# A change to a kernel

A Trainium2 kernel in raw Bass for eight cores. Each change is traced through the code before it is run; then its result is given, and at the end why.

## The inputs

The reference program's inputs, by name, type and shape, before any split over the cores:

~~~text
dense_ctx: float32 [1024, 16]
ids: int32 [1024, 32]
tbl_0: float32 [12500, 64]
tbl_1: float32 [125000, 64]
tbl_2: float32 [1250, 64]
tbl_3: float32 [125000, 64]
tbl_4: float32 [125000, 64]
tbl_5: float32 [1000, 64]
tbl_6: float32 [1250, 64]
tbl_7: float32 [1000, 64]
tbl_8: float32 [1250, 64]
tbl_9: float32 [1250, 64]
tbl_10: float32 [12500, 64]
tbl_11: float32 [1000, 64]
tbl_12: float32 [1000, 64]
tbl_13: float32 [1000, 64]
tbl_14: float32 [12500, 64]
tbl_15: float32 [1250, 64]
tbl_16: float32 [12500, 64]
tbl_17: float32 [1250, 64]
tbl_18: float32 [1250, 64]
tbl_19: float32 [1250, 64]
tbl_20: float32 [1250, 64]
tbl_21: float32 [12500, 64]
tbl_22: float32 [12500, 64]
tbl_23: float32 [1000, 64]
tbl_24: float32 [1000, 64]
tbl_25: float32 [12500, 64]
tbl_26: float32 [1000, 64]
tbl_27: float32 [1000, 64]
tbl_28: float32 [1000, 64]
tbl_29: float32 [1250, 64]
tbl_30: float32 [1250, 64]
tbl_31: float32 [1000, 64]
W_top1: float32 [208, 512]
b_top1: float32 [512]
W_top2: float32 [512, 256]
b_top2: float32 [256]
W_top3: float32 [256, 1]
L0_rec_w0: float32 [128, 1024]
L0_rec_b0: float32 [128]
L0_rec_w1: float32 [128, 2048]
L0_rec_b1: float32 [128]
~~~

## The kernel

This version passes the check below. Lines that stand in the diff are not repeated here, as marked.

~~~python
from contextlib import ExitStack
import numpy as np
import concourse.bass as bass
from concourse import mybir
F32 = mybir.dt.float32
F32R = mybir.dt.float32r
I32 = mybir.dt.int32
ALU = mybir.AluOpType
ACT = mybir.ActivationFunctionType
AXIS = mybir.AxisListType
CORES = 8
P = 128
FIELDS = 32
DIM = 64
HID = 64
DIRECT = 64
OUT = HID + DIRECT
N = 512
SPT = N // DIM
HALF = FIELDS // 2
GATHERS = FIELDS * SPT // P
X_ROWS = 2 * FIELDS
GROUPS = P // FIELDS
RIGHTS = FIELDS // GROUPS
UNIT = RIGHTS // 2
LEFTS = HID // FIELDS
PLAIN = (0, 0)
SPLIT = ((0, UNIT), (1, 0), (1, UNIT))
NSPLIT = len(SPLIT)
LEFT0_STEP = 4
X_SLOTS = 3
# ... lines 32 to 53 stand in the diff
    with ExitStack() as ctx:
        def sb(name, shape, dt=F32):
            return ctx.enter_context(nc.sbuf_tensor(name, shape, dt))
        def ps(name, shape):
            return ctx.enter_context(nc.psum_tensor(name, shape, F32))
        def sem(name):
            return ctx.enter_context(nc.semaphore(name))
        id_base = sb("id_base", [P, GATHERS * TILES + GATHERS], I32)
        table_rows = sb("table_rows", [P, GATHERS * TILES], I32)
        rows = sb("rows", [P, TILES, GATHERS, DIM])
        xrot = sb("xrot", [P, X_SLOTS, RIGHTS, N])
        xoth = sb("xoth", [P, OTHER_SLOTS, N])
# ... lines 66 to 71 stand in the diff
        zps = sb("zps", [P, STACK_SLOTS, N], F32R)
        zp = sb("zp", [P, UNIT, N])
        z = sb("z", [P, NSPLIT, UNIT, N])
        zh = sb("zh", [P, NSPLIT, UNIT, N], F32R)
        zl = sb("zl", [P, NSPLIT, UNIT, N], F32R)
        sum_low = sb("sum_low", [P, S])
        sum_high = sb("sum_high", [P, S])
        w0 = sb("w0", [P, KINDS, OUT])
        wp = sb("wp", [P, PAIR_TILES, OUT], F32R)
        w1p = sb("w1p", [P, UNIT, OUT])
        w1h = sb("w1h", [P, NSPLIT, UNIT, OUT], F32R)
        w1l = sb("w1l", [P, NSPLIT, UNIT, OUT], F32R)
        cols = sb("cols", [P, columns.shape[1]])
# ... lines 85 to 94 stand in the diff
        bias0 = cols[:, 0:1]
        bias1 = cols[:, 1:2]
        biasA = cols[:, 2:2 + M1]
        biasB = cols[:, 2 + M1:2 + M1 + M2]
        wC = cols[:, 2 + M1 + M2:2 + M1 + 2 * M2]
        y0 = ps("y0", [P, N])
        other = ps("other", [P, N])
        y1 = ps("y1", [P, 2, N])
        left = ps("left", [P, 2, LEFTS, N])
        topA = left[:, :, :, :].rearrange("p s l n -> p (s l) n")
        ids_in = sem("ids_in")
        rows_known = sem("rows_known")
        gathered = [sem(f"gathered{t}") for t in range(TILES)]
        x_written = [sem(f"x_written{t}") for t in range(TILES)]
        w0_in = sem("w0_in")
        cols_in = sem("cols_in")
# ... lines 111 to 121 stand in the diff
        other_ready = sem("other_ready")
        alone_in = [sem(f"alone_in{t}") for t in range(ALONE)]
        alone_made = sem("alone_made")
        set_in = sem("set_in")
        set_made = sem("set_made")
        set_high = sem("set_high")
        set_low = sem("set_low")
        stack_in = [sem(f"stack_in{s}") for s in range(STACK_SLOTS)]
        left_ready = [sem(f"left_ready{i}") for i in range(LEFTS)]
        z0_made = sem("z0_made")
        plain_made = sem("plain_made")
        z_made = [sem(f"z_made{i}") for i in range(NSPLIT)]
        z_high = [sem(f"z_high{i}") for i in range(NSPLIT)]
        z_low = [sem(f"z_low{i}") for i in range(NSPLIT)]
        l0_done = sem("l0_done")
        plain_done = sem("plain_done")
        high_done = [sem(f"high_done{i}") for i in range(NSPLIT)]
        low_done = [sem(f"low_done{i}") for i in range(NSPLIT)]
        direct_relu = sem("direct_relu")
        direct_summed = sem("direct_summed")
        last_relu = sem("last_relu")
        last_summed = sem("last_summed")
        hA_mm = sem("hA_mm")
        hA_ready = [sem(f"hA_ready{e}") for e in range(2)]
        hB_mm = sem("hB_mm")
        hB_ready = sem("hB_ready")
        y_mm = sem("y_mm")
        y_ready = sem("y_ready")
        y_out = sem("y_out")
        X_LOADS = GROUPS * 16
        OTHER_LOADS = GROUPS * 16
        STACK_LOADS = 3 * 16
        LEFT_PARTS = (2, 4)
        LAST = TILES - 1
        block = ctx.enter_context(nc.Block())
        def at_least(eng, s, value):
            if value > 0:
                eng.wait_ge(s, value)
        def view(ap, offset, dims):
            return bass.AP(ap.tensor, ap.offset + offset, [list(ap.ap[0])] + [list(d) for d in dims])
        def x_rows(t, row, dims):
# ... lines 163 to 168 stand in the diff
        def load_other(eng, t):
            for g in range(GROUPS):
                eng.dma_start(xoth[FIELDS * g:FIELDS * (g + 1), t % OTHER_SLOTS, :],
                              x_rows(t, LEFT0_STEP * g, [[N, FIELDS], [1, N]])).then_inc(other_in[t % OTHER_SLOTS], 16)
        @block.gpsimd
        def _(pool):
            pool.wait_ge(ids_in, 16)
            nc.gpsimd.tensor_tensor(
                table_rows[:].rearrange("p (t g) -> p t g", g=GATHERS),
                id_base[:, 0:GATHERS * TILES].rearrange("p (t g) -> p t g", g=GATHERS),
                view(id_base[:], GATHERS * TILES, [[0, TILES], [1, GATHERS]]),
                ALU.add).then_inc(rows_known, 1)
            pool.wait_ge(rows_known, 1)
            def gather(t, g):
                n = GATHERS * t + g
                pool.indirect_dma_start(
                    out=rows[:, t, g, :], out_offset=None, in_=table,
                    in_offset=bass.IndirectOffsetOnAxis(ap=table_rows[:, n:n + 1], axis=0),
                ).then_inc(gathered[t], 16)
            def low1(i, t):
                pool.wait_ge(z_high[i], t + 1)
                at_least(pool, low_done[i], t)
                nc.gpsimd.tensor_tensor(zl[:, i, :, :], z[:, i, :, :], zh[:, i, :, :].bitcast(F32),
                                        ALU.subtract).then_inc(z_low[i], 1)
            for t in range(EARLY_GATHERS):
                for g in range(GATHERS):
                    gather(t, g)
            for t in range(TILES):
                low1(0, t)
                if t + EARLY_GATHERS < TILES:
                    gather(t + EARLY_GATHERS, 0)
                if t < LAST:
                    low1(1, t)
                if t + EARLY_GATHERS < TILES:
                    gather(t + EARLY_GATHERS, 1)
                if t < LAST - 1:
                    low1(2, t)
        @block.sync
        def _(sp):
            sp.dma_start(id_base[:], ids).then_inc(ids_in, 16)
            def load_x(t, halves):
                s = t % X_SLOTS
                for h in halves:
                    for g in range(GROUPS):
                        src = x_rows(t, RIGHTS * g + UNIT * h, [[N, FIELDS], [1, UNIT * N]])
# ... lines 214 to 223 stand in the diff
                    both = [[N, HALF], [X_ROWS * N, PAIR_TILES], [1, N]]
                    sp.dma_start(xlow[g:g + PAIR_ROWS, :], x_rows(PAIR_TILES * n, 0, both)).then_inc(set_in, 16)
                    sp.dma_start(xhigh[g:g + PAIR_ROWS, :], x_rows(PAIR_TILES * n, HALF, both)).then_inc(set_in, 16)
            def stack_pair(n):
                k = next(k for k, s in enumerate(SETS) if n in s)
                g = PAIR_ROWS * SETS[k].index(n)
                s = n % STACK_SLOTS
                sp.wait_ge(set_high, k + 1)
                sp.wait_ge(set_low, k + 1)
                if n > SETS[0][0] + 1:
                    sp.wait_ge(l0_done, PAIR_TILES * (n - 1))
                for part, source in enumerate((zqh, zqh, zql)):
                    sp.dma_start(zps[PAIR_ROWS * part:PAIR_ROWS * (part + 1), s, :].bitcast(F32),
# ... lines 237 to 274 stand in the diff
                    sp.wait_ge(x_written[u], 32)
                    sp.wait_ge(other_ready, u - OTHER_SLOTS + 1)
                    load_other(sp, u)
                    sp.wait_ge(z_made[NSPLIT - 1], t + 1)
                    load_x(u, range(2))
                if t + 1 in SET_AT:
                    k = SET_AT.index(t + 1)
# ... lines 282 to 288 stand in the diff
                        sp.wait_ge(x_written[u], 32)
                    sp.dma_start(sum_low[DIRECT:LOW, :], dense).then_inc(top_in, 16)
                    sp.dma_start(wA[0:LOW, 0, :], W_top1[0:LOW, :]).then_inc(top_in, 16)
                    sp.dma_start(wA[:, 1, :], W_top1[LOW:LOW + OUT, :]).then_inc(top_in, 16)
                    sp.dma_start(wB, W_top2.rearrange("(m p) n -> p m n", p=P)).then_inc(top_in, 16)
            sp.wait_ge(y_ready, 1)
            sp.dma_start(out.rearrange("b a -> a b"), yrow[0:1, :]).then_inc(y_out, 16)
# ... lines 296 to 310 stand in the diff
                nc.scalar.activation(other[:], xoth[:, t % OTHER_SLOTS, :], ACT.Copy).then_inc(other_ready, 1)
            def hidden_out(t, i):
                act.wait_ge(l0_done, t + 1)
                at_least(act, z_made[0 if i == 0 else NSPLIT - 1], t - 1)
                pieces = ((0, 0, HID), (HID, 0, HID)) if i == 0 else tuple(
                    (FIELDS * g, FIELDS * (1 - g % 2), FIELDS) for g in range(GROUPS))
                for dst, h, n in pieces:
                    nc.scalar.activation(left[dst:dst + n, t % 2, i, :], y0[DIRECT + h:DIRECT + h + n, :], ACT.Relu,
                                         bias=bias0[DIRECT + h:DIRECT + h + n, :]).then_inc(left_ready[i], 1)
            def direct_out(t):
                act.wait_ge(l0_done, t + 1)
                nc.scalar.activation(y0[0:DIRECT, :], y0[0:DIRECT, :], ACT.Relu,
                                     bias=bias0[0:DIRECT, :]).then_inc(direct_relu, 1)
            def last_out(t):
                act.wait_ge(low_done[NSPLIT - 1], t + 1)
                nc.scalar.activation(y1[:, t % 2, :], y1[:, t % 2, :], ACT.Relu, bias=bias1).then_inc(last_relu, 1)
            def round1(i, t):
                act.wait_ge(z_made[i], t + 1)
                at_least(act, high_done[i], t)
                at_least(act, z_low[i], t)
                nc.scalar.activation(zh[:, i, :, :], z[:, i, :, :], ACT.Copy).then_inc(z_high[i], 1)
            def round_set(k):
# ... lines 333 to 367 stand in the diff
                nc.scalar.activation(hA[:, m, :], topA[:, m, 0:S], ACT.Relu,
                                     bias=biasA[:, m:m + 1]).then_inc(hA_ready[0], 1)
            for m in range(M2):
                act.wait_ge(hB_mm, m + 1)
                nc.scalar.activation(hB[:, m, :], (y0 if m else other)[:, 0:S], ACT.Relu,
                                     bias=biasB[:, m:m + 1]).then_inc(hB_ready, 1)
            act.wait_ge(y_mm, 1)
# ... lines 375 to 408 stand in the diff
                nc.vector.tensor_tensor(zq[mine, :], xlow[mine, :], xhigh[mine, :], ALU.mult).then_inc(set_made, 1)
            def low_set(k):
# ... lines 411 to 417 stand in the diff
                                        ALU.subtract).then_inc(set_low, 1)
            def operands(unit, t):
# ... lines 420 to 431 stand in the diff
                nc.vector.tensor_tensor(z[:, i, :, :], hidden, x, ALU.mult).then_inc(z_made[i], 1)
            def low1(i, t):
                dve.wait_ge(z_high[i], t + 1)
                at_least(dve, low_done[i], t)
                nc.vector.tensor_tensor(zl[:, i, :, :], z[:, i, :, :], zh[:, i, :, :].bitcast(F32),
                                        ALU.subtract).then_inc(z_low[i], 1)
            def sum_direct(t):
                dve.wait_ge(direct_relu, t + 1)
                nc.vector.reduce_sum(sum_low[0:DIRECT, t * SPT:(t + 1) * SPT],
                                     y0[0:DIRECT, :].rearrange("p (a d) -> p a d", d=DIM),
                                     axis=AXIS.X).then_inc(direct_summed, 1)
            def sum_last(t):
                dve.wait_ge(last_relu, t + 1)
# ... lines 445 to 461 stand in the diff
                if t in SET_AT:
                    products_set(SET_AT.index(t))
# ... lines 464 to 469 stand in the diff
            low1(1, LAST)
            low1(2, LAST)
            sum_last(LAST)
            for m in range(1, M1, 2):
                dve.wait_ge(hA_mm, m + 1)
                nc.vector.tensor_scalar(hA[:, m, :], topA[:, m, 0:S], biasA[:, m:m + 1], 0.0, op0=ALU.add,
                                        op1=ALU.max).then_inc(hA_ready[1], 1)
        @block.tensor
        def _(pe):
            def layer0(t):
                if t:
                    for i in range(LEFTS):
                        pe.wait_ge(left_ready[i], t * LEFT_PARTS[i])
                    pe.wait_ge(direct_summed, t)
                for j in range(UNIT):
                    pe.wait_ge(z0_made, 2 * t + j * 2 // UNIT + 1)
                    nc.tensor.matmul(y0[:], w0[:, j, :], z0[:, j, :], start=(j == 0), stop=False)
# ... lines 487 to 503 stand in the diff
                pe.wait_ge(z_high[i], t + 1)
                for j in range(UNIT):
                    for w in (w1h, w1l):
                        mm = nc.tensor.matmul(y1[:, t % 2, :], w[:, i, j, :], zh[:, i, j, :], start=False, stop=False)
                mm.then_inc(high_done[i], 1)
            def layer1_low(i, t):
                pe.wait_ge(z_low[i], t + 1)
                for j in range(UNIT):
# ... lines 512 to 535 stand in the diff
                    pe.wait_ge(top_in, 4 * 16)
                    pe.wait_ge(direct_summed, TILES)
                    pe.wait_ge(z_made[NSPLIT - 1], TILES)
                    for m in range(M1):
# ... lines 540 to 547 stand in the diff
            for m in range(M1):
                nc.tensor.matmul(topA[:, m, 0:S], wA[:, 1, m * P:(m + 1) * P], sum_high[:], start=False,
                                 stop=True).then_inc(hA_mm, 1)
            for a in range(M1):
                pe.wait_ge(hA_ready[a % 2], a // 2 + 1)
                for m in range(M2):
                    mm = nc.tensor.matmul((y0 if m else other)[:, 0:S], wB[:, a, m * P:(m + 1) * P], hA[:, a, :],
                                          start=(a == 0), stop=(a == M1 - 1))
                    if a == M1 - 1:
                        mm.then_inc(hB_mm, 1)
            for m in range(M2):
                pe.wait_ge(hB_ready, m + 1)
                mm = nc.tensor.matmul(y1[0:1, 0, 0:S], wC[:, m:m + 1], hB[:, m, :],
                                      start=(m == 0), stop=(m == M2 - 1))
            mm.then_inc(y_mm, 1)
def pair_fields():
    g, q = (a.reshape(P, 1) for a in np.unravel_index(np.arange(P), (GROUPS, FIELDS)))
    j = np.arange(UNIT).reshape(1, UNIT)
    left = np.broadcast_to((LEFT0_STEP * g + q) % FIELDS, (P, UNIT))
# ... lines 567 to 575 stand in the diff
    from concourse.bass_utils import run_bass_kernel_spmd
    a = {name: np.asarray(value) for name, value in inputs.items()}
    ids, dense = a["ids"], a["dense_ctx"]
    B = ids.shape[0]
    S = B // CORES
    TILES = S // SPT
    tables = [a[f"tbl_{f}"] for f in range(FIELDS)]
    table = np.concatenate(tables, axis=0)
    starts = np.cumsum([0] + [t.shape[0] for t in tables[:-1]]).astype(np.int32)
    base = np.repeat(starts.reshape(GATHERS, HALF), SPT, axis=1).T
    def direct_first(w):
        return np.concatenate([w[HID:], w[:HID]], axis=0)
# ... lines 588 to 594 stand in the diff
    units = [w1[FIELDS * ((g + i) % LEFTS) + q, (RIGHTS * g + first + j + q) % FIELDS] for i, first in (PLAIN,) + SPLIT]
    w1_blocks = np.ascontiguousarray(np.stack(units, axis=1))
    W1 = a["W_top1"]
    W_top1 = np.concatenate([W1[:DIRECT], W1[DIRECT + OUT:], W1[DIRECT:DIRECT + OUT]], axis=0)
    W_top2 = np.ascontiguousarray(a["W_top2"])
    columns = np.concatenate([direct_first(a["L0_rec_b0"]).reshape(P, 1), a["L0_rec_b1"].reshape(P, 1),
                              a["b_top1"].reshape(-1, P).T, a["b_top2"].reshape(-1, P).T,
                              a["W_top3"].reshape(-1, P).T], axis=1)
    columns = np.ascontiguousarray(columns)
    maps = []
    for core in range(CORES):
# ... lines 606 to 619 stand in the diff
~~~

## The check

Each version is built for the chip and then run in the instruction-level simulator with its race detector on. The run must end, and the outputs must be finite and agree with the reference within bounds. A version can fail by a data race, a semaphore race, a deadlock, NaN or inf, wrong values, a read of memory that it has not written, or a refusal by the build. The simulator fills memory that was never written with NaN and refuses most reads of bytes that still belong to an earlier tile. The race detector takes semaphore waits and drains, with what follows from them, as order. Queue order serves between TensorE's matmuls and transposes, except in the row-tile case below; on another engine it does not order a compute instruction's write after an earlier compute instruction's read, whatever the distance. It also counts as data races, when nothing orders them, two engines on one PSUM bank and 32-partition quadrant, reads included; two matmuls from different row tiles of one tiling mode into one bank and quadrant; and two Pool instructions in which different Q7 cores both read or both write the same 16 partitions, the cores being counted from each operand's start partition. A wait on an engine's compute instruction covers its earlier compute instructions. Most reads of SBUF or PSUM bytes last written under another tensor's name are refused, padding included.

## Change 1, to the kernel above

~~~diff
--- before.py
+++ after.py
@@ -32,22 +32,25 @@
 OTHER_SLOTS = 2
 STACK_SLOTS = 2
 PAIR_TILES = 2
-ALONE = PAIR_TILES
-SETS = ((1, 2, 3), (4, 5), (6, 7))
-SET_AT = (0, 5, 9)
+ALONE = 2 * PAIR_TILES
+SETS = ((2, 3, 4), (5, 6, 7))
+SET_AT = (2, 8)
 PAIR_ROWS = HALF * PAIR_TILES
 STACK = 3 * PAIR_ROWS
 EARLY_GATHERS = 10
 EARLY_WRITES = 8
-WARM_BEFORE, WARM_BETWEEN = 7, 14
-def build(nc, ids, table, w0_pairs, w1_blocks, W_top1, W_top2, columns, dense, out):
+KIND_ALONE = UNIT
+KIND_STACK = UNIT + 1
+FIRST_KINDS = UNIT + 1
+KINDS = FIRST_KINDS + PAIR_TILES
+WARM_BEFORE, WARM_BETWEEN = 7, 2
+def build(nc, ids, table, w0_pairs, w0_stacks, w1_blocks, W_top1, W_top2, columns, dense, out):
     S = dense.shape[1]
     DENSE = dense.shape[0]
     TILES = S // SPT
     H1, H2 = W_top1.shape[1], W_top2.shape[1]
     M1, M2 = H1 // P, H2 // P
     LOW = DIRECT + DENSE
-    KINDS = UNIT + PAIR_TILES + 1
     assert FIELDS * 2 == HID == DIM and HALF * SPT == P and TILES % PAIR_TILES == 0
     assert M1 == 2 * LEFTS and M2 == 2 and LOW <= P and TILES > EARLY_GATHERS > EARLY_WRITES
     x_dram = nc.dram_tensor("x_rows", (TILES, X_ROWS, N), F32, kind="Internal").ap()
@@ -66,6 +69,7 @@
         xlow = sb("xlow", [P, N])
         xhigh = sb("xhigh", [P, N])
         z0 = sb("z0", [P, UNIT, N])
+        za = sb("za", [P, N])
         zq = sb("zq", [P, N])
         zqh = sb("zqh", [P, N], F32R)
         zql = sb("zql", [P, N], F32R)
@@ -85,10 +89,10 @@
         hA = sb("hA", [P, M1, S])
         hB = sb("hB", [P, M2, S])
         yrow = sb("yrow", [1, S])
-        flat = z[:, :, :, :].rearrange("p i j n -> p (i j n)")
-        PAIRS = KINDS * OUT
-        w0_ab = flat[:, 0:2 * PAIRS].rearrange("p (e k o) -> p e k o", e=2, k=KINDS)
-        w1s = flat[:, 2 * PAIRS:2 * PAIRS + NSPLIT * UNIT * OUT].rearrange("p (i j o) -> p i j o", i=NSPLIT, j=UNIT)
+        flat = z[:, :, :, :].rearrange("p i j n -> p i (j n)")
+        w0_ab = flat[:, 1, 0:2 * FIRST_KINDS * OUT].rearrange("p (e k o) -> p e k o", e=2, k=FIRST_KINDS)
+        w1s = flat[:, 2, 0:NSPLIT * UNIT * OUT].rearrange("p (i j o) -> p i j o", i=NSPLIT, j=UNIT)
+        w0_st = hA[:, :, :].rearrange("p m s -> p (m s)").rearrange("p (e k o) -> p e k o", e=2, k=PAIR_TILES)
         flat_rows = rows[:, :, :, :].rearrange("p t g d -> p (t g d)")
         wA = flat_rows[:, 0:2 * H1].rearrange("p (k n) -> p k n", k=2)
         wB = flat_rows[:, 2 * H1:2 * H1 + M1 * H2].rearrange("p (m n) -> p m n", m=M1)
@@ -111,11 +115,14 @@
         w1_in = sem("w1_in")
         w1p_in = sem("w1p_in")
         top_in = sem("top_in")
+        w0_stack_in = sem("w0_stack_in")
         w0_folded = sem("w0_folded")
+        stack_folded = sem("stack_folded")
         wp_high = sem("wp_high")
         wp_low = sem("wp_low")
         w1_high = sem("w1_high")
         w1_low = sem("w1_low")
+        x_start_in = [sem(f"x_start_in{h}") for h in range(2)]
         x_first_in = [sem(f"x_first_in{s}") for s in range(X_SLOTS)]
         x_second_in = [sem(f"x_second_in{s}") for s in range(X_SLOTS)]
         other_in = [sem(f"other_in{s}") for s in range(OTHER_SLOTS)]
@@ -163,6 +170,15 @@
             return bass.AP(x_dram.tensor, x_dram.offset + (t * X_ROWS + row) * N, [list(d) for d in dims])
         def set_pairs_before(k):
             return sum(len(s) for s in SETS[:k])
+        def first_loads(t):
+            return (t // X_SLOTS + (1 if t % X_SLOTS else 0)) * X_LOADS
+        def second_loads(t):
+            return (t // X_SLOTS + 1) * X_LOADS
+        def load_alone(eng, t):
+            g = FIELDS * t
+            for part, row in ((xlow, 0), (xhigh, HALF)):
+                eng.dma_start(part[g:g + FIELDS, :],
+                              x_rows(t, row, [[N, FIELDS], [1, N]])).then_inc(alone_in[t], 16)
         def write_x(eng, t, copy):
             dst = x_rows(t, copy * FIELDS, [[DIM, P], [HALF * N, GATHERS], [1, DIM]])
             eng.dma_start(dst, rows[:, t, :, :]).then_inc(x_written[t], 16)
@@ -214,10 +230,12 @@
                         sp.dma_start(
                             xrot[FIELDS * g:FIELDS * (g + 1), s, UNIT * h:UNIT * (h + 1), :].rearrange("p j n -> p (j n)"),
                             src).then_inc((x_second_in if h else x_first_in)[s], 16)
-            def load_alone(t):
-                g = FIELDS * t
-                sp.dma_start(xlow[g:g + HALF, :], x_rows(t, 0, [[N, HALF], [1, N]])).then_inc(alone_in[t], 16)
-                sp.dma_start(xhigh[g:g + HALF, :], x_rows(t, HALF, [[N, HALF], [1, N]])).then_inc(alone_in[t], 16)
+            def load_start(h):
+                n = UNIT // 2
+                for g in range(GROUPS):
+                    src = x_rows(0, RIGHTS * g + n * h, [[N, FIELDS], [1, n * N]])
+                    sp.dma_start(xrot[FIELDS * g:FIELDS * (g + 1), 0, n * h:n * (h + 1), :].rearrange("p j n -> p (j n)"),
+                                 src).then_inc(x_start_in[h], 16)
             def load_set(k):
                 for m, n in enumerate(SETS[k]):
                     g = PAIR_ROWS * m
@@ -237,38 +255,39 @@
                                  source[g:g + PAIR_ROWS, :].bitcast(F32)).then_inc(stack_in[s], 16)
             sp.wait_ge(gathered[0], 16 * GATHERS)
             write_x(sp, 0, 0)
+            write_x(sp, 0, 1)
             sp.wait_ge(x_written[0], 32)
-            load_x(0, [0])
-            load_alone(0)
-            sp.wait_ge(gathered[1], 16 * GATHERS)
-            write_x(sp, 1, 0)
-            write_x(sp, 1, 1)
+            load_start(0)
+            load_start(1)
             load_x(0, [1])
             sp.wait_ge(x_written[1], 32)
             load_other(sp, 1)
+            load_alone(sp, 1)
             load_x(1, [0])
-            load_alone(1)
-            load_x(1, [1])
-            for t in range(2, EARLY_WRITES):
+            for t in range(2, 4):
                 sp.wait_ge(gathered[t], 16 * GATHERS)
                 for copy in range(2):
                     write_x(sp, t, copy)
-                if t == 3:
-                    sp.wait_ge(x_written[2], 32)
-                    sp.wait_ge(other_ready, 1)
-                    load_other(sp, 2)
-                    load_x(2, range(2))
-            for t in range(3, EARLY_WRITES):
-                sp.wait_ge(x_written[t], 32)
-            sp.wait_ge(alone_made, ALONE)
-            load_set(0)
+            load_x(1, [1])
+            sp.wait_ge(x_written[2], 32)
+            sp.wait_ge(other_ready, 1)
+            load_other(sp, 2)
+            load_alone(sp, 2)
+            load_x(2, [0])
+            sp.wait_ge(x_written[3], 32)
+            load_alone(sp, 3)
+            load_x(2, [1])
+            for t in range(4, EARLY_WRITES):
+                sp.wait_ge(gathered[t], 16 * GATHERS)
+                for copy in range(2):
+                    write_x(sp, t, copy)
             for t in range(TILES):
                 if t + EARLY_WRITES < TILES:
                     sp.wait_ge(gathered[t + EARLY_WRITES], 16 * GATHERS)
                     for copy in range(2):
                         write_x(sp, t + EARLY_WRITES, copy)
                 n = t // PAIR_TILES + 1
-                if t % PAIR_TILES == 0 and PAIR_TILES * n < TILES:
+                if t % PAIR_TILES == 0 and ALONE <= PAIR_TILES * n < TILES:
                     stack_pair(n)
                 if t + X_SLOTS < TILES:
                     u = t + X_SLOTS
@@ -282,7 +301,10 @@
                     for n in SETS[k]:
                         for u in range(PAIR_TILES * n, PAIR_TILES * (n + 1)):
                             sp.wait_ge(x_written[u], 32)
-                    sp.wait_ge(set_made, k)
+                    if k:
+                        sp.wait_ge(set_made, k)
+                    else:
+                        sp.wait_ge(alone_made, ALONE)
                     load_set(k)
                 if t == TILES - X_SLOTS:
                     for u in range(TILES):
@@ -296,15 +318,6 @@
             sp.wait_ge(y_out, 16)
         @block.scalar
         def _(act):
-            act.wait_ge(ids_in, 16)
-            act.dma_start(w0_ab, w0_pairs).then_inc(w0_in, 16)
-            act.dma_start(w1s, w1_blocks[:, 1:, :, :]).then_inc(w1_in, 16)
-            act.dma_start(cols[:], columns).then_inc(cols_in, 16)
-            act.dma_start(w1p[:], w1_blocks[:, 0, :, :]).then_inc(w1p_in, 16)
-            act.wait_ge(gathered[0], 16 * GATHERS)
-            write_x(act, 0, 1)
-            act.wait_ge(x_written[0], 32)
-            load_other(act, 0)
             def place_other(t):
                 act.wait_ge(other_in[t % OTHER_SLOTS], (t // OTHER_SLOTS + 1) * OTHER_LOADS)
                 at_least(act, z0_made, 2 * t)
@@ -333,35 +346,53 @@
                 act.wait_ge(set_made, k + 1)
                 if k:
                     for s in range(STACK_SLOTS):
-                        used = [n for n in range(SETS[k][0]) if n % STACK_SLOTS == s and n]
+                        used = [n for n in range(SETS[0][0], SETS[k][0]) if n % STACK_SLOTS == s]
                         act.wait_ge(stack_in[s], len(used) * STACK_LOADS)
                 rows_of = slice(0, PAIR_ROWS * len(SETS[k]))
                 nc.scalar.activation(zqh[rows_of, :], zq[rows_of, :], ACT.Copy).then_inc(set_high, 1)
-            act.wait_ge(w0_folded, 2)
-            nc.scalar.activation(wp[0:STACK, :, :], w0[0:STACK, UNIT:UNIT + PAIR_TILES, :], ACT.Copy).then_inc(wp_high, 1)
+            act.wait_ge(ids_in, 16)
+            act.dma_start(w0_ab, w0_pairs).then_inc(w0_in, 16)
+            act.wait_ge(gathered[0], 16)
+            act.dma_start(w1p[:], w1_blocks[:, 0, :, :]).then_inc(w1p_in, 16)
+            act.dma_start(cols[:], columns).then_inc(cols_in, 16)
+            act.wait_ge(gathered[0], 16 * GATHERS)
+            act.dma_start(w1s, w1_blocks[:, 1:, :, :]).then_inc(w1_in, 16)
+            act.wait_ge(cols_in, 16)
+            nc.scalar.activation(hB[:, 0, 0:1], bias0, ACT.Copy)
+            act.wait_ge(x_written[0], 32)
+            load_other(act, 0)
+            load_alone(act, 0)
+            place_other(0)
+            act.wait_ge(gathered[1], 16 * GATHERS)
+            for copy in range(2):
+                write_x(act, 1, copy)
+            act.dma_start(w0_st, w0_stacks).then_inc(w0_stack_in, 16)
             act.wait_ge(w1_in, 16)
             nc.scalar.activation(w1h[:], w1s, ACT.Copy).then_inc(w1_high, 1)
-            act.wait_ge(cols_in, 16)
-            place_other(0)
-            place_other(1)
             hidden_out(0, 0)
             hidden_out(0, 1)
             direct_out(0)
+            act.wait_ge(stack_folded, 1)
+            nc.scalar.activation(wp[0:STACK, :, :], w0[0:STACK, KIND_STACK:KINDS, :], ACT.Copy).then_inc(wp_high, 1)
             for t in range(TILES):
                 round1(0, t)
                 if t:
                     last_out(t - 1)
-                if t + 2 < TILES:
-                    place_other(t + 2)
                 if t in SET_AT:
                     round_set(SET_AT.index(t))
                 round1(1, t)
-                if t + 1 < TILES:
+                if t == 0:
+                    place_other(1)
+                elif t + 1 < TILES:
                     hidden_out(t + 1, 0)
                 round1(2, t)
                 if t + 1 < TILES:
+                    if t == 0:
+                        hidden_out(t + 1, 0)
                     hidden_out(t + 1, 1)
                     direct_out(t + 1)
+                if t + 2 < TILES:
+                    place_other(t + 2)
             last_out(LAST)
             for m in range(0, M1, 2):
                 act.wait_ge(hA_mm, m + 1)
@@ -375,34 +406,31 @@
             nc.scalar.activation(yrow[0:1, :], y1[0:1, 0, 0:S], ACT.Copy).then_inc(y_ready, 1)
         @block.vector
         def _(dve):
-            dve.wait_ge(w0_in, 16)
-            nc.vector.tensor_tensor(w0[:], w0_ab[:, 0, :, :], w0_ab[:, 1, :, :], ALU.add).then_inc(w0_folded, 1)
-            dve.wait_ge(w0_folded, 1)
-            nc.vector.tensor_copy(w0[0:FIELDS, 0, :], w0_ab[0:FIELDS, 0, 0, :]).then_inc(w0_folded, 1)
-            dve.wait_ge(wp_high, 1)
-            mine = slice(PAIR_ROWS, 2 * PAIR_ROWS)
-            nc.vector.tensor_tensor(wp[mine, :, :], w0[mine, UNIT:UNIT + PAIR_TILES, :], wp[mine, :, :].bitcast(F32),
-                                    ALU.subtract).then_inc(wp_low, 1)
-            dve.wait_ge(w1_high, 1)
-            nc.vector.tensor_tensor(w1l[:], w1s, w1h[:].bitcast(F32), ALU.subtract).then_inc(w1_low, 1)
+            def low_stack():
+                dve.wait_ge(wp_high, 1)
+                mine = slice(PAIR_ROWS, 2 * PAIR_ROWS)
+                nc.vector.tensor_tensor(wp[mine, :, :], w0[mine, KIND_STACK:KINDS, :], wp[mine, :, :].bitcast(F32),
+                                        ALU.subtract).then_inc(wp_low, 1)
             def products0(t, halves=range(2)):
                 s = t % X_SLOTS
-                dve.wait_ge(x_first_in[s], (t // X_SLOTS + 1) * X_LOADS)
+                if t:
+                    dve.wait_ge(x_first_in[s], first_loads(t))
+                else:
+                    dve.wait_ge(x_start_in[halves[0]], X_LOADS)
                 dve.wait_ge(other_ready, t + 1)
                 at_least(dve, l0_done, t)
                 n = UNIT // 2 * len(halves)
                 mine = slice(halves[0] * UNIT // 2, halves[0] * UNIT // 2 + n)
                 nc.vector.tensor_tensor(z0[:, mine, :], view(other[:], 0, [[0, n], [1, N]]),
                                         xrot[:, s, mine, :], ALU.mult).then_inc(z0_made, len(halves))
-            def products_alone(t):
-                dve.wait_ge(alone_in[t], 32)
-                mine = slice(FIELDS * t, FIELDS * t + HALF)
-                nc.vector.tensor_tensor(zq[mine, :], xlow[mine, :], xhigh[mine, :], ALU.mult).then_inc(alone_made, 1)
+            def products_alone(tiles):
+                for t in tiles:
+                    dve.wait_ge(alone_in[t], 32)
+                mine = slice(FIELDS * tiles[0], FIELDS * (tiles[-1] + 1))
+                nc.vector.tensor_tensor(za[mine, :], xlow[mine, :], xhigh[mine, :], ALU.mult).then_inc(alone_made, len(tiles))
             def products_set(k):
                 dve.wait_ge(set_in, 32 * set_pairs_before(k + 1))
-                if k == 0:
-                    dve.wait_ge(l0_done, ALONE)
-                else:
+                if k:
                     dve.wait_ge(set_high, k)
                     dve.wait_ge(set_low, k)
                 mine = slice(0, PAIR_ROWS * len(SETS[k]))
@@ -411,7 +439,7 @@
                 dve.wait_ge(set_high, k + 1)
                 if k:
                     for s in range(STACK_SLOTS):
-                        used = [n for n in range(SETS[k][0]) if n % STACK_SLOTS == s and n]
+                        used = [n for n in range(SETS[0][0], SETS[k][0]) if n % STACK_SLOTS == s]
                         dve.wait_ge(stack_in[s], len(used) * STACK_LOADS)
                 mine = slice(0, PAIR_ROWS * len(SETS[k]))
                 nc.vector.tensor_tensor(zql[mine, :], zq[mine, :], zqh[mine, :].bitcast(F32),
@@ -420,12 +448,22 @@
                 i, first = unit
                 s = t % X_SLOTS
                 dve.wait_ge(left_ready[i], (t + 1) * LEFT_PARTS[i])
-                dve.wait_ge((x_second_in if first else x_first_in)[s], (t // X_SLOTS + 1) * X_LOADS)
+                if first:
+                    dve.wait_ge(x_second_in[s], second_loads(t))
+                elif t:
+                    dve.wait_ge(x_first_in[s], first_loads(t))
+                else:
+                    for h in range(2):
+                        dve.wait_ge(x_start_in[h], X_LOADS)
                 return view(left[:, t % 2, i, :], 0, [[0, UNIT], [1, N]]), xrot[:, s, first:first + UNIT, :]
-            def products_plain(t):
+            def products_plain(t, halves):
+                n = UNIT // halves
                 hidden, x = operands(PLAIN, t)
                 at_least(dve, plain_done, t)
-                nc.vector.tensor_tensor(zp[:], hidden, x, ALU.mult).then_inc(plain_made, 1)
+                for h in range(halves):
+                    mine = slice(n * h, n * (h + 1))
+                    nc.vector.tensor_tensor(zp[:, mine, :], hidden[:, mine, :], x[:, mine, :],
+                                            ALU.mult).then_inc(plain_made, 2 // halves)
             def products1(i, t):
                 hidden, x = operands(SPLIT[i], t)
                 at_least(dve, z_low[i], t)
@@ -445,17 +483,30 @@
                 nc.vector.reduce_sum(sum_high[:, t * SPT:(t + 1) * SPT],
                                      y1[:, t % 2, :].rearrange("p (a d) -> p a d", d=DIM),
                                      axis=AXIS.X).then_inc(last_summed, 1)
+            dve.wait_ge(w0_in, 16)
+            nc.vector.tensor_tensor(w0[:, 0:FIRST_KINDS, :], w0_ab[:, 0, :, :], w0_ab[:, 1, :, :], ALU.add).then_inc(w0_folded, 1)
+            dve.wait_ge(w0_folded, 1)
+            nc.vector.tensor_copy(w0[0:FIELDS, 0, :], w0_ab[0:FIELDS, 0, 0, :]).then_inc(w0_folded, 1)
             for half in range(2):
                 products0(0, [half])
-            for t in range(ALONE):
-                products_alone(t)
+            products_alone([0])
+            dve.wait_ge(w1_high, 1)
+            nc.vector.tensor_tensor(w1l[:], w1s, w1h[:].bitcast(F32), ALU.subtract).then_inc(w1_low, 1)
+            dve.wait_ge(w0_stack_in, 16)
+            nc.vector.tensor_tensor(w0[:, KIND_STACK:KINDS, :], w0_st[:, 0, :, :], w0_st[:, 1, :, :],
+                                    ALU.add).then_inc(stack_folded, 1)
             dve.wait_ge(w1_low, 1)
             for t in range(TILES):
-                products_plain(t)
+                products_plain(t, 1 if t else 2)
                 products1(0, t)
                 sum_direct(t)
-                if t + 1 < TILES:
-                    products0(t + 1)
+                if t == 0:
+                    low_stack()
+                else:
+                    if t == 1:
+                        products_alone([2, 3])
+                    if t + 1 < TILES:
+                        products0(t + 1)
                 if t == LAST:
                     low1(2, t - 1)
                 products1(1, t)
@@ -464,6 +515,9 @@
                 if t and t < LAST:
                     sum_last(t - 1)
                 products1(2, t)
+                if t == 0:
+                    products_alone([1])
+                    products0(1)
                 if t in SET_AT:
                     low_set(SET_AT.index(t))
             sum_last(LAST - 1)
@@ -487,17 +541,17 @@
                 if t < ALONE:
                     pe.wait_ge(alone_made, t + 1)
                     mine = slice(FIELDS * t, FIELDS * t + HALF)
-                    mm = nc.tensor.matmul(y0[:], w0[mine, UNIT + PAIR_TILES, :], zq[mine, :], start=False, stop=True)
+                    mm = nc.tensor.matmul(y0[:], w0[mine, KIND_ALONE, :], za[mine, :], start=False, stop=True)
                 else:
                     n = t // PAIR_TILES
                     s = n % STACK_SLOTS
-                    pe.wait_ge(stack_in[s], len([m for m in range(1, n + 1) if m % STACK_SLOTS == s]) * STACK_LOADS)
+                    pe.wait_ge(stack_in[s], len([m for m in range(SETS[0][0], n + 1) if m % STACK_SLOTS == s]) * STACK_LOADS)
                     mm = nc.tensor.matmul(y0[:], wp[0:STACK, t % PAIR_TILES, :], zps[0:STACK, s, :], start=False, stop=True)
                 mm.then_inc(l0_done, 1)
             def layer1_plain(t):
                 at_least(pe, last_summed, t - 1)
-                pe.wait_ge(plain_made, t + 1)
                 for j in range(UNIT):
+                    pe.wait_ge(plain_made, 2 * t + j * 2 // UNIT + 1)
                     mm = nc.tensor.matmul(y1[:, t % 2, :], w1p[:, j, :], zp[:, j, :], start=(j == 0), stop=False)
                 mm.then_inc(plain_done, 1)
             def layer1_high(i, t):
@@ -512,24 +566,27 @@
                     mm = nc.tensor.matmul(y1[:, t % 2, :], w1h[:, i, j, :], zl[:, i, j, :], start=False,
                                           stop=(i == NSPLIT - 1 and j == UNIT - 1))
                 mm.then_inc(low_done[i], 1)
-            def keep_warm(n):
+            def keep_warm(n, w):
                 for _ in range(n):
-                    nc.tensor.matmul(y1[:, 1, :], w1h[:, 0, 0, :], w1h[:, 0, :, :].rearrange("p k o -> p (k o)"),
+                    nc.tensor.matmul(y1[:, 1, :], w[:, 0, :], w[:, 0:UNIT, :].rearrange("p k o -> p (k o)"),
                                      start=True, stop=True)
-            pe.wait_ge(w1_high, 1)
+            pe.wait_ge(w0_in, 16)
+            keep_warm(WARM_BEFORE, w0_ab[:, 0, :, :])
             pe.wait_ge(w0_folded, 2)
-            pe.wait_ge(x_first_in[0], X_LOADS)
-            keep_warm(WARM_BEFORE)
             layer0(0)
-            keep_warm(WARM_BETWEEN)
+            keep_warm(WARM_BETWEEN, w0)
             pe.wait_ge(w1p_in, 16)
             pe.wait_ge(w1_low, 1)
-            pe.wait_ge(wp_low, 1)
             for t in range(TILES):
                 layer1_plain(t)
                 if t:
                     layer1_low(2, t - 1)
                 layer1_high(0, t)
+                if t == 0:
+                    layer1_high(1, t)
+                    layer1_high(2, t)
+                if t == ALONE - 1:
+                    pe.wait_ge(wp_low, 1)
                 if t + 1 < TILES:
                     layer0(t + 1)
                 if t == LAST:
@@ -540,8 +597,9 @@
                         nc.tensor.matmul(topA[:, m, 0:S], wA[0:LOW, 0, m * P:(m + 1) * P], sum_low[0:LOW, :],
                                          start=True, stop=False)
                 layer1_low(0, t)
-                layer1_high(1, t)
-                layer1_high(2, t)
+                if t:
+                    layer1_high(1, t)
+                    layer1_high(2, t)
                 layer1_low(1, t)
             layer1_low(2, LAST)
             pe.wait_ge(last_summed, TILES)
@@ -567,9 +625,9 @@
     right = (RIGHTS * g + j + q) % FIELDS
     r, tile = (a.reshape(P, 1) for a in np.unravel_index(np.arange(P) % PAIR_ROWS, (HALF, PAIR_TILES)))
     mine = (tile == np.arange(PAIR_TILES).reshape(1, PAIR_TILES)) & (np.arange(P).reshape(P, 1) < STACK)
-    alone = (q < HALF) & (g < ALONE)
-    left = np.concatenate([left, np.where(mine, r, FIELDS), np.where(alone, q, FIELDS)], axis=1)
-    right = np.concatenate([right, np.where(mine, r + HALF, FIELDS), np.where(alone, q + HALF, FIELDS)], axis=1)
+    alone = q < HALF
+    left = np.concatenate([left, np.where(alone, q, FIELDS), np.where(mine, r, FIELDS)], axis=1)
+    right = np.concatenate([right, np.where(alone, q + HALF, FIELDS), np.where(mine, r + HALF, FIELDS)], axis=1)
     return left, right
 def kernel(**inputs):
     import concourse.bacc as bacc
@@ -588,7 +646,9 @@
     w0 = direct_first(a["L0_rec_w0"]).reshape(OUT, FIELDS, FIELDS)
     w0 = np.pad(w0, ((0, 0), (0, 1), (0, 1))).transpose(1, 2, 0)
     left, right = pair_fields()
-    w0_pairs = np.ascontiguousarray(np.stack([w0[left, right], w0[right, left]], axis=1))
+    both = np.stack([w0[left, right], w0[right, left]], axis=1)
+    w0_pairs = np.ascontiguousarray(both[:, :, :FIRST_KINDS])
+    w0_stacks = np.ascontiguousarray(both[:, :, FIRST_KINDS:])
     w1 = a["L0_rec_w1"].reshape(OUT, HID, FIELDS).transpose(1, 2, 0)
     g, q = (v.reshape(P, 1) for v in np.unravel_index(np.arange(P), (GROUPS, FIELDS)))
     j = np.arange(UNIT).reshape(1, UNIT)
@@ -606,14 +666,14 @@
         mine = slice(core * S, (core + 1) * S)
         by_row = ids[mine].reshape(TILES, SPT, GATHERS, HALF).transpose(3, 1, 0, 2).reshape(P, TILES * GATHERS)
         maps.append({"in_ids": np.ascontiguousarray(np.concatenate([by_row, base], axis=1)),
-                     "in_table": table, "in_w0": w0_pairs, "in_w1": w1_blocks, "in_W_top1": W_top1,
+                     "in_table": table, "in_w0": w0_pairs, "in_w0_stacks": w0_stacks, "in_w1": w1_blocks, "in_W_top1": W_top1,
                      "in_W_top2": W_top2, "in_columns": columns,
                      "in_dense": np.ascontiguousarray(dense[mine].T)})
     nc = bacc.Bacc("TRN2", target_bir_lowering=False)
     aps = {name: nc.dram_tensor(name, v.shape, mybir.dt.from_np(v.dtype), kind="ExternalInput").ap()
            for name, v in maps[0].items()}
     out = nc.dram_tensor("out_y", (S, 1), F32, kind="ExternalOutput").ap()
-    build(nc, aps["in_ids"], aps["in_table"], aps["in_w0"], aps["in_w1"], aps["in_W_top1"], aps["in_W_top2"],
+    build(nc, aps["in_ids"], aps["in_table"], aps["in_w0"], aps["in_w0_stacks"], aps["in_w1"], aps["in_W_top1"], aps["in_W_top2"],
           aps["in_columns"], aps["in_dense"], out)
     r = run_bass_kernel_spmd(nc, maps, core_ids=list(range(CORES)))
     return np.concatenate([r.results[core]["out_y"] for core in range(CORES)], axis=0)
~~~

### Trace

1. Hunks in diff order.
 - Constants: ALONE 2→4, `SETS = ((2, 3, 4), (5, 6, 7))`, `SET_AT = (2, 8)`, new kind indices, a `w0_stacks` input.
 - Buffers: new `za`; `w0_ab` now in z[:,1], `w1s` in z[:,2], `w0_st` in hA.
 - Semaphores: `w0_stack_in`, `stack_folded`, `x_start_in[2]`; four `alone_in`.
 - Helpers: `first_loads`, `second_loads`, `load_alone` (now 32 rows per part), `load_start`.
 - SP: new prologue, stack and set conditions.
 - ACT: new prologue with `act.wait_ge(gathered[0], 16)`; `place_other` and `hidden_out` moved.
 - DVE: alone products into `za`, plain products in two parts at t=0, `low_stack` moved into t=0.
 - PE: warm-up operands, alone matmuls at rows 0/32/64/96, layer1_high moved earlier at t=0.
 - Host: kinds reordered, weights split.

2. Shapes. UNIT=4, FIRST_KINDS=5, KINDS=7, and eight pairs give TILES=16, S=128. `w0_ab` takes 2·5·128=1280 of the 2048 elements in z[:,1]; `w1s` takes 1536 of 2048 in z[:,2]. hA has 4·128=512 elements, which is 2·2·128, so `w0_st` fits exactly. Host order is four units, alone, two stack kinds, matching KIND_ALONE=4 and KIND_STACK=5. Growth is 2 KiB for `za`.

3. Is a weight staging area overwritten while still read? The PE warm-up reads `w0_ab` after `pe.wait_ge(w0_in, 16)`. products1(1,0) writes z[:,1] only after `left_ready[1]`, which follows `l0_done` from layer0(0), later on the in-order PE; layer0 also waited for `w0_folded` 2, so both DVE reads are over. z[:,2] is read by ACT into w1h and by DVE into w1l; DVE waits `w1_low` 1 before the loop. `w0_st` is read before `stack_folded`, and hA is written only in the tail, behind ACT's wait on it. Closed, and all reads keep the names z and hA.

4. Start of x. SP writes both copies of tile 0, waits 32, then `load_start(0)` and `load_start(1)` fill columns 0–1 and 2–3, each counting 64 on its own `x_start_in[h]`. products0(0,[h]) waits for 64 of its half. Tile 3 reuses slot 0: first_loads(3)=64, the first use of `x_first_in[0]`, correct because tile 0 no longer counts there. first_loads(1)=64, first_loads(4)=128, second_loads(3)=128. SP's load of tile 3 waits `z_made[2]` ≥ 1, behind all DVE reads of tile 0. Highest source row is 24+31+7=62, under 64.

5. Alone tiles. xhigh for 32 rows reads rows 16..47, so both copies are needed: waits of 32 on `x_written[0..3]` precede each load. `alone_made` goes 1, 2, then 4; layer0 waits 1, 2, 3, 4. products_alone([2,3]) covers partitions 64–127, all written by the 32-row loads. The matmuls use 16 rows starting at 0, 32, 64 and 96. Is 96 legal? The Trainium skill on the tensor engine names 0/32/64/96 as tile positions. Successive row tiles into y0 are separated by the l0_done, left_ready and direct_summed waits. Closed.

6. Sets and stacks. load_set(0) is issued at SP t=1 after x_written 4..9 and `alone_made` 4; products_alone([2,3]) runs at DVE t=1, before SP needs it. products_set(0) at t=2 waits 96; ACT rounds, low_set ends DVE t=2. stack_pair(2) at SP t=2 follows, filling slot 0 with 48 for layer0(4) at PE t=3. Pair 4 reuses slot 0 after l0_done 6, tiles 4 and 5 being done. At t=8, set 1 waits slot 0 for 96 and slot 1 for 48, satisfied by pairs 2, 4 and 3. Pair 5 follows low_set(1) at t=8 and serves layer0(10). No cycle.

7. t=0 ordering. ACT: round1(0), round1(1), place_other(1), round1(2), then hidden_out(1,0). DVE: plain, products1(0), sum_direct, low_stack, products1(1), products1(2), alone [1], products0(1). PE: plain, high 0, 1, 2, then layer0(1). layer0(1) needs z0_made 4 and alone_made 2, which DVE reaches with `other_ready` 2, produced by ACT before its wait on `l0_done` 2. place_other(2) waits z0_made 4. place_other(t+2) at the end of iteration t is still ahead of products0(t+2). SP's prologue waits x_written[1], written by ACT after place_other(0), whose load waits only on x_written[0]. No deadlock.

8. PSUM. place_other waits z0_made of the previous tile, so ACT's write to `other` does not meet a DVE read. Warm-up fills y1 slot 1, first used for real by layer1_plain(1) with start=True; no other engine reads it earlier. plain_made: 1, 2 at t=0, then +2 per tile; the PE waits 2t+1 and 2t+2. Closed.

9. The hB warm copy `nc.scalar.activation(hB[:, 0, 0:1], bias0, ACT.Copy)` reads cols after cols_in 16. hB is rewritten in the tail, after ACT's waits on DVE work that itself waited on later ACT increments. Closed. low_stack waits wp_high; PE waits wp_low at t=3, before wp is first used.

10. The new ACT wait: `act.wait_ge(gathered[0], 16)`. Which increment meets it? Pool runs `gather(0, 0)` and `gather(0, 1)` back to back, each `.then_inc(gathered[t], 16)` with t=0, with no wait between them. Total 32, so 16 is a partial count with two DMAs in flight. The Trainium skill on DMA says that two DMAs in flight sharing a semaphore can fill each other's count, and that DMA completion on the engines is not ordered by the queue. So 16 can come from gather 0, gather 1 or a mixture.

11. Can anything order them? Gather 1 waits on nothing that ACT does after this wait. Other DMA waits on shared counters ask for the whole amount issued so far: 32 on x_written, 64 on x_start_in, 48 multiples on stack_in, 96 on set_in, with the next group issued only after a consumer's wait. This wait is the only one seen that asks for part of an open group. The data does not depend on it: it merely delays w1p, and the next wait, for 32, guards later work. So values stay right, but the wait itself is one that different increments can meet.

12. Weighing. Buffers, counts and orders otherwise close. The one fault is the partial wait on `gathered[0]`, present on every schedule and met near the start. The forecast is a semaphore race report there; what remains open is whether the detector takes two gathers of one Pool queue as ordered increments, in which case the version would pass.

Verdict before the run: it fails with a semaphore race (chance of passing: 30 in 100).

### Result

The version failed with a semaphore race.

~~~text
SemaphoreRace: Activation (I-661) waits for semaphore $102 gathered0 >= 16, which can be met by Pool (I-57) (incremented it to 16) and also by Pool (I-60) (incremented it to 32): on hardware the wait may pass after either.
~~~

## Trying a fix

Steps 10 and 11 hold: Activation's wait on `gathered0` for 16 is a partial count, and Pool's I-57 (to 16) or I-60 (to 32) can meet it. A repair must ask for the full `16 * GATHERS`; the `w1p` and `cols` loads stay behind the gather.

~~~diff
--- before.py
+++ after.py
@@ -353,5 +353,5 @@
             act.wait_ge(ids_in, 16)
             act.dma_start(w0_ab, w0_pairs).then_inc(w0_in, 16)
-            act.wait_ge(gathered[0], 16)
+            act.wait_ge(gathered[0], 16 * GATHERS)
             act.dma_start(w1p[:], w1_blocks[:, 0, :, :]).then_inc(w1p_in, 16)
             act.dma_start(cols[:], columns).then_inc(cols_in, 16)
~~~

With the full 32, both gathers of tile 0 must have finished, and nothing else raises `gathered[0]`. Pool's gathers wait on nothing from Activation, so no cycle appears, and the later wait for 32 becomes redundant. No buffer or count moves. The remaining risk is a second fault elsewhere in this large change, in the reordered first tile or the reused staging areas, that the first report hid; the printed waits there appear closed. Chance of passing: 82 in 100.

The patched version passed the check.

The run confirms the full wait; the patched version was not run on a chip. The patch cures the fault, but `w1p` and `cols` no longer load beside a late second gather, and the later full wait is redundant. "must ask for the full": separate semaphores, or no early wait, would also do. "Pool's gathers wait on nothing from Activation" holds for the first `EARLY_GATHERS` tiles; the gathers after them follow `low1`, which waits on `z_high`.

## Why change 1 failed

A wait on a semaphore that several DMAs in flight increment is safe only if each increment that it does not count is ordered after the wait or after the increments that it counts. Neither holds between the two gathers. Before the change, the printed waits on `gathered` asked for `16 * GATHERS`.

By the code, only the checker objects. Between the two waits ACT issues just the loads of `w1p` and `cols`, which touch no gathered row, so passing early changes timing, not values.

The trace in hindsight. The forecast was right; steps 10 and 11 decided it.

Two statements are wrong, neither affecting the outcome. Step 11: "it merely delays w1p"; the `cols` load also stands between the two waits. Step 7: "whose load waits only on x_written[0]"; before `load_other(act, 0)` ACT also waits for `ids_in`, `gathered[0]` and `cols_in`. These have producers that do not depend on ACT's later work, so no cycle follows.

The result settles step 12's doubt: the detector does not take two gathers of one Pool queue as ordered increments.

To carry over. When a change adds a wait on a semaphore that several DMAs in flight increment, check that each increment its threshold leaves out is ordered after the wait or after the increments that it counts. Where neither holds, the count identifies no particular DMA, and the check reports that even if no data depends on it.
